# A change to a kernel

A Trainium2 kernel in raw Bass. Each change is traced through the code before it is run; then its result is given, and at the end why.

## The reference

~~~python
import numpy as np
import jax
import jax.numpy as jnp
def _softmax(x, axis=-1):
    return jax.nn.softmax(x, axis=axis)
def _gelu(x):
    return jax.nn.gelu(x, approximate=True)
def _silu(x):
    return jax.nn.silu(x)
def _sigmoid(x):
    return jax.nn.sigmoid(x)
def _layernorm(x, axis=-1, eps=1e-05):
    m = jnp.mean(x, axis=axis, keepdims=True)
    v = jnp.var(x, axis=axis, keepdims=True)
    return (x - m) / jnp.sqrt(v + eps)
def _scatter_add(tgt, idx, src, axis=0):
    return tgt.at[idx].add(src)
def _segment_sum(src, seg, n):
    return jax.ops.segment_sum(src, seg, n)
kernel_name = 'mk_macaron_d1_jaxref_r4_484ca6'
def setup_inputs(seed: int=0):
    np.random.seed(seed)
    _w = jnp.asarray
    def _L0_attn_setup():
        import jax, jax.numpy as jnp
        import numpy as np
        B, T, D = (4, 512, 256)
        H = 4
        K = D // H
        V = D // H
        M = 64
        GATE_LOGIT_NORMALIZER = 8.0
        NORM_EPS = 1e-05
        def _swish(x):
            return x * jax.nn.sigmoid(x)
        def _gsa_recurrence(q, k, v, s, g, scale):
            b, t, h, dk = q.shape
            dv = v.shape[-1]
            m = s.shape[-1]
            def step(carry, inp):
                hk, hv = carry
                q_t, k_t, v_t, s_t, g_t = inp
                ge = jnp.exp(g_t)
                hk = hk * ge[:, :, None, :] + k_t[..., :, None] * s_t[..., None, :]
                logits = jnp.einsum('bhk,bhkm->bhm', q_t * scale, hk)
                p = jax.nn.softmax(logits, axis=-1)
                hv = hv * ge[..., :, None] + s_t[..., :, None] * v_t[..., None, :]
                o_t = jnp.einsum('bhm,bhmv->bhv', p, hv)
                return ((hk, hv), o_t)
            init = (jnp.zeros((b, h, dk, m), q.dtype), jnp.zeros((b, h, m, dv), q.dtype))
            xs = tuple((jnp.moveaxis(a, 1, 0) for a in (q, k, v, s, g)))
            _, o = jax.lax.scan(step, init, xs)
            return jnp.moveaxis(o, 0, 1)
        key = jax.random.key(seed)
        ks = jax.random.split(key, 6)
        sc = lambda n: 1.0 / np.sqrt(n)
        return {'x': jax.random.normal(ks[0], (B, T, D), jnp.float32), 'Wq': jax.random.normal(ks[1], (D, H * K), jnp.float32) * sc(D), 'Wk': jax.random.normal(ks[2], (D, H * K), jnp.float32) * sc(D), 'Wv': jax.random.normal(ks[3], (D, H * V), jnp.float32) * sc(D), 'Wf': jax.random.normal(ks[4], (D, H * M), jnp.float32) * sc(D), 'g_norm_w': jnp.ones((V,), jnp.float32), 'Wo': jax.random.normal(ks[5], (H * V, D), jnp.float32) * sc(H * V)}
    _L0_attn_in = _L0_attn_setup()
    def _L0_ffn_setup():
        import jax, jax.numpy as jnp
        import numpy as np
        D_MODEL, D_FF, D2, DL = (256, 1024, 64, 64)
        D1 = D_FF // D2
        BATCH, SEQ = (2, 256)
        KERNEL_SCALE = D2 ** 0.5
        key = jax.random.key(seed)
        ks = jax.random.split(key, 7)
        xav = lambda k, shape, fan: jax.random.normal(k, shape, jnp.float32) * (2.0 / sum(fan)) ** 0.5
        x = jax.random.normal(ks[0], (BATCH, SEQ, D_MODEL), jnp.float32)
        m1 = xav(ks[1], (D_MODEL, DL), (D_MODEL, DL))
        m2 = xav(ks[2], (DL, D1, D2), (DL, D_FF))
        mb = jax.random.normal(ks[3], (D1, D2), jnp.float32)
        w1 = xav(ks[4], (D_MODEL, D1, D2), (D_MODEL, D_FF))
        w2 = xav(ks[5], (D2, D1, D_MODEL), (D_FF, D_MODEL)) * KERNEL_SCALE
        b2 = jax.random.normal(ks[6], (D_MODEL,), jnp.float32)
        return {'x': x, 'm1': m1, 'm2': m2, 'mb': mb, 'w1': w1, 'w2': w2, 'b2': b2}
    _L0_ffn_in = _L0_ffn_setup()
    _d = {'L0_attn_x': _L0_attn_in['x'], 'L0_attn_Wq': _L0_attn_in['Wq'], 'L0_attn_Wk': _L0_attn_in['Wk'], 'L0_attn_Wv': _L0_attn_in['Wv'], 'L0_attn_Wf': _L0_attn_in['Wf'], 'L0_attn_g_norm_w': _L0_attn_in['g_norm_w'], 'L0_attn_Wo': _L0_attn_in['Wo'], 'L0_ffn_m1': _L0_ffn_in['m1'], 'L0_ffn_m2': _L0_ffn_in['m2'], 'L0_ffn_mb': _L0_ffn_in['mb'], 'L0_ffn_w1': _L0_ffn_in['w1'], 'L0_ffn_w2': _L0_ffn_in['w2'], 'L0_ffn_b2': _L0_ffn_in['b2']}
    _x0 = _d['L0_attn_x']
    _d['L0_attn_x'] = jax.random.normal(jax.random.fold_in(jax.random.key(seed), 1), (32, 512, 256), dtype=_x0.dtype)
    del _x0
    return _d
def reference(L0_attn_x, L0_attn_Wq, L0_attn_Wk, L0_attn_Wv, L0_attn_Wf, L0_attn_g_norm_w, L0_attn_Wo, L0_ffn_m1, L0_ffn_m2, L0_ffn_mb, L0_ffn_w1, L0_ffn_w2, L0_ffn_b2):
    def _L0_attn_ref(x, Wq, Wk, Wv, Wf, g_norm_w, Wo):
        import jax, jax.numpy as jnp
        import numpy as np
        B, T, D = (4, 512, 256)
        H = 4
        K = D // H
        V = D // H
        M = 64
        GATE_LOGIT_NORMALIZER = 8.0
        NORM_EPS = 1e-05
        def _swish(x):
            return x * jax.nn.sigmoid(x)
        def _gsa_recurrence(q, k, v, s, g, scale):
            b, t, h, dk = q.shape
            dv = v.shape[-1]
            m = s.shape[-1]
            def step(carry, inp):
                hk, hv = carry
                q_t, k_t, v_t, s_t, g_t = inp
                ge = jnp.exp(g_t)
                hk = hk * ge[:, :, None, :] + k_t[..., :, None] * s_t[..., None, :]
                logits = jnp.einsum('bhk,bhkm->bhm', q_t * scale, hk)
                p = jax.nn.softmax(logits, axis=-1)
                hv = hv * ge[..., :, None] + s_t[..., :, None] * v_t[..., None, :]
                o_t = jnp.einsum('bhm,bhmv->bhv', p, hv)
                return ((hk, hv), o_t)
            init = (jnp.zeros((b, h, dk, m), q.dtype), jnp.zeros((b, h, m, dv), q.dtype))
            xs = tuple((jnp.moveaxis(a, 1, 0) for a in (q, k, v, s, g)))
            _, o = jax.lax.scan(step, init, xs)
            return jnp.moveaxis(o, 0, 1)
        b, t, d = x.shape
        q = _swish((x @ Wq).reshape(b, t, H, K))
        k = _swish((x @ Wk).reshape(b, t, H, K))
        v = (x @ Wv).reshape(b, t, H, V)
        f = jax.nn.log_sigmoid((x @ Wf).reshape(b, t, H, M)) / GATE_LOGIT_NORMALIZER
        s = 1.0 - jnp.exp(f)
        o = _gsa_recurrence(q, k, v, s, f, scale=K ** (-0.5))
        o = o * jax.lax.rsqrt(jnp.mean(o * o, axis=-1, keepdims=True) + NORM_EPS) * g_norm_w
        return o.reshape(b, t, H * V) @ Wo
    def _L0_ffn_ref(x, m1, m2, mb, w1, w2, b2):
        import jax, jax.numpy as jnp
        import numpy as np
        D_MODEL, D_FF, D2, DL = (256, 1024, 64, 64)
        D1 = D_FF // D2
        BATCH, SEQ = (2, 256)
        KERNEL_SCALE = D2 ** 0.5
        x_shape = x.shape
        xf = x.reshape(-1, x_shape[-1])
        d1 = w1.shape[1]
        lr = xf @ m1
        mask_logits = jnp.einsum('bl,lxy->bxy', lr, m2) + mb
        quant_mask = jnp.argmax(mask_logits, axis=-1)
        w1p = jnp.transpose(w1, (1, 2, 0))
        w2p = jnp.transpose(w2, (1, 0, 2))
        j = jnp.arange(d1)[None, :]
        w = w1p[j, quant_mask]
        mid = jnp.einsum('ai,aji->aj', xf, w)
        relu = jax.nn.relu(mid)
        v = w2p[j, quant_mask]
        res = jnp.einsum('ai,aij->aj', relu, v) + b2
        return res.reshape(x_shape)
    x = L0_attn_x
    x = x + 0.5 * _L0_ffn_ref(_layernorm(x, axis=-1), L0_ffn_m1, L0_ffn_m2, L0_ffn_mb, L0_ffn_w1, L0_ffn_w2, L0_ffn_b2)
    x = x + _L0_attn_ref(_layernorm(x, axis=-1), L0_attn_Wq, L0_attn_Wk, L0_attn_Wv, L0_attn_Wf, L0_attn_g_norm_w, L0_attn_Wo)
    x = x + 0.5 * _L0_ffn_ref(_layernorm(x, axis=-1), L0_ffn_m1, L0_ffn_m2, L0_ffn_mb, L0_ffn_w1, L0_ffn_w2, L0_ffn_b2)
    return x
_drawn_inputs = setup_inputs
def setup_inputs(seed=0):
    import zlib
    import numpy as np
    out = dict(_drawn_inputs(seed))
    spreads = {'L0_attn_g_norm_w': (1.0, 0.2)}
    factors = {'L0_attn_Wq': 8.0, 'L0_attn_Wk': 8.0}
    for name, (base, spread) in spreads.items():
        noise = np.random.default_rng([zlib.crc32(name.encode()), seed]).standard_normal(out[name].shape)
        drawn = base * np.exp(spread * noise) if base else spread * noise
        out[name] = jnp.asarray(drawn.astype(out[name].dtype))
    for name, factor in factors.items():
        out[name] = (out[name] * factor).astype(out[name].dtype)
    return out
~~~

## The kernel

This version passes the check below. Parts that the changes do not touch are left out, as marked.

~~~python
from contextlib import ExitStack
import concourse.bass as bass
from concourse import mybir
P = 128
class Tile:
    def __init__(self, n0, base, tiles, i=None, unroll=2):
        self.n = n0 if i is None else i * unroll + n0
        self.row = self.n - base
        self.slot = n0 % 2
        self.half = n0 // 2 if i is None else i * (unroll // 2) + n0 // 2
        self.ring = n0 % 4
        self.chunk = (n0 - base) % 4
        self.quarter = n0 // 4 if i is None else i * (unroll // 4) + n0 // 4
        self.seq = (n0 - base) // 4 if i is None else i * (unroll // 4) + (n0 - base) // 4
        self.last = base + tiles
    def has(self, lag):
        return not isinstance(self.n, int) or 0 <= self.n - lag < self.last
def after(eng, sem, tile, lag=0):
    if tile.has(lag):
        eng.wait_ge(sem, tile.n + (1 - lag))
def after_dma(eng, sems, tile, lag=0):
    if tile.has(lag):
        eng.wait_ge(sems[tile.slot], tile.half * 16 + 16 * (1 - lag // 2))
def after_ring_dma(eng, sems, tile, lag=0):
    if tile.has(lag):
        back, ring = divmod(tile.ring - lag, 4)
        eng.wait_ge(sems[ring], tile.quarter * 16 + 16 * (1 + back))
class Phase:
    def __init__(self, stages, tiles, base, unroll, longest_lag, starts_at, opening=None, closing=None):
        self.stages = [(*entry, 0)[:3] for entry in stages]
        self.tiles, self.base, self.unroll, self.starts_at = tiles, base, unroll, starts_at
        self.opening, self.closing = opening, closing
        low = min(o for _, o, _ in self.stages)
        high = max(o for _, o, _ in self.stages)
        self.first, self.end = -high, tiles - low
        self.loop_from = -(-(longest_lag - low) // unroll) * unroll
        self.trips = (tiles - high - self.loop_from) // unroll
        self.loop_to = self.loop_from + self.trips * unroll
    def step(self, s, i=None):
        if s == self.first and self.opening:
            self.opening()
        for stage, offset, extra in self.stages:
            if i is not None or 0 <= s + offset < self.tiles + extra:
                stage(Tile(self.base + s + offset, self.base, self.tiles, i, self.unroll))
        if s == self.end - 1 and self.closing:
            self.closing()
# ... lines 47 to 58 left out
def build(nc, a, out, tiles, d_model, d_ff, d2, d_low, heads):
    f32, f16, bf16 = mybir.dt.float32, mybir.dt.float16, mybir.dt.bfloat16
# ... lines 61 to 75 left out
    HD = d_model // heads
    PAIRS = d_model // P
    CHUNKS = 4
    GATE = 1.0 / 8.0
    QK_SCALE = float(HD) ** -0.5
    MIDDLE = P // 2
    ctx = ExitStack()
    with ctx:
        def sb(name, shape, dt=f32):
            return ctx.enter_context(nc.sbuf_tensor(name, shape, dt))
        def sem(name):
            return ctx.enter_context(nc.semaphore(name))
        def pair(name):
            return [sem(f"{name}0"), sem(f"{name}1")]
        def four(name):
            return [sem(f"{name}{r}") for r in range(4)]
# ... lines 92 to 103 left out
        eps_col = sb("eps_col", [P, 1])
        eps_sum_col = sb("eps_sum_col", [P, 1])
        ident32 = sb("ident32", [P, P])
# ... lines 107 to 114 stand in the diff
        x_res = sb("x_res", [P, 2, d_model])
        x_out = sb("x_out", [P, 2, d_model])
        step = sb("step", [P, GROUPS, d2 + 2], bf16)
        low_h1 = sb("low_h1", [P, 2, P], f16)
        low_hl = sb("low_hl", [P, 2, P], f16)
        runmax = sb("runmax", [P, d_ff])
# ... lines 121 to 126 stand in the diff
        loaded = {n: sem(f"loaded_{n}") for n in names + ["b2", "wqkfv", "wo", "g"]}
        mb_rows_placed = sem("mb_rows_placed")
# ... lines 129 to 154 left out
            def stats(self, dve, t, made=None):
                after(dve, self.centred, t, lag=2)
                after(dve, self.var_eps_made, t, lag=2)
                if made is None:
                    after_dma(dve, self.loaded, t)
                else:
                    after(dve, made, t)
                nc.vector.bn_stats(self.stats_sb[:, t.slot], self.x[:, t.slot]).then_inc(self.stats_made, 1)
# ... lines 163 to 166 left out
            def centre(self, pool, t):
                after(pool, self.moments_made, t)
                nc.gpsimd.tensor_tensor(self.var_eps[:, t.slot], self.moments[:, t.slot, 1:2], eps_col[:, 0:1],
                                        ALU.add).then_inc(self.var_eps_made, 1)
                after(pool, self.var_eps_made, t)
                after(pool, self.low_made, t, lag=2)
                nc.gpsimd.tensor_tensor(self.rstd[:, t.slot], self.var_eps[:, t.slot], minus_half[:, 0:1],
                                        ALU.pow).then_inc(self.rstd_made, 1)
                nc.gpsimd.tensor_tensor(self.xc[:, t.slot], self.x[:, t.slot],
                                        self.moments[:, t.slot, 0:1].broadcast_to([P, d_model]), ALU.subtract
                                        ).then_inc(self.centred, 1)
# ... lines 178 to 188 left out
            def turn(self, sp, t, read):
                if isinstance(t.n, int):
                    after(sp, self.low_made, t)
                    after(sp, read, t, lag=4)
                sp.dma_start_transpose(self.xT_hl[:, t.ring].rearrange("p n k t -> p (n k) t"),
                                       self.xn_hl[:, t.slot].rearrange("p n d -> p (n d)")
                                       ).then_inc(self.xT_turned[t.ring], 16)
        norm = Norm("ffn", x_in)
        norm2 = Norm("att", x_out)
        with ExitStack() as staging:
# ... lines 199 to 255 left out
            def make_attention_consts(pool):
# ... lines 257 to 266 left out
                nc.gpsimd.memset(half_f[:, :], 1.0).then_inc(masks_zeroed, 1)
                pool.wait_ge(masks_zeroed, 3)
                nc.gpsimd.affine_select(out=half_f[:, :], in_=half_f[:, :], compare_op=ALU.is_ge,
# ... lines 270 to 277 stand in the diff
                nc.gpsimd.tensor_scalar(ramp16[:, :], tri_f[:, :], GATE, None, ALU.mult).then_inc(masks_made, 1)
                nc.gpsimd.memset(own_head[:, :], 0.0).then_inc(masks_zeroed, 1)
                pool.wait_ge(masks_zeroed, 4)
                for h in range(P // HD):
                    nc.gpsimd.memset(own_head[h * HD:(h + 1) * HD, h * HD:(h + 1) * HD], 1.0
# ... lines 283 to 289 stand in the diff
                nc.scalar.activation(m2_high2[:, :], m2_f[:, :], ACT.Copy, scale=S_LOW).then_inc(highs_made, 1)
            def round_up(act):
                act.wait_ge(loaded["w1"], 16)
                nc.scalar.activation(w1_hl[:, 0], w1_f[:, :, :], ACT.Copy, scale=S_UP).then_inc(highs_made, 1)
            def round_down(act):
                act.wait_ge(loaded["w2"], 32)
                nc.scalar.activation(w2_hl[:, 0], w2_f[:, :, :], ACT.Copy, scale=S_DOWN).then_inc(highs_made, 1)
                act.wait_ge(loaded["b2"], 16)
                nc.scalar.activation(half_b2[:, :], b2_f[:, :], ACT.Copy, scale=0.5).then_inc(highs_made, 1)
            def round_attention(act):
                act.wait_ge(loaded["wqkfv"], 64)
                nc.scalar.activation(wqkfv_hl[:, 0], wqkfv_f[:, :, :, :].rearrange("p k n d -> p k (n d)"),
                                     ACT.Copy, scale=S_ATT).then_inc(highs_made, 1)
                act.wait_ge(wo_scaled, 1)
                nc.scalar.activation(wo_hl[:, 0], wo_f[:, :, :], ACT.Copy, scale=S_ATT).then_inc(highs_made, 1)
# ... lines 305 to 357 left out
        def first_only(prepare, eng):
            def stage(t):
                if isinstance(t.n, int) and t.n == 0:
                    prepare(eng)
            return stage
        def ffn_phase(src, dst, base, starts_at, low_ps, res_ps, projected=None):
# ... lines 364 to 366 left out
            D = d_model
# ... lines 368 to 373 left out
            def on_sync(sp):
                def load_residual(t):
                    after(sp, out_made, t, lag=2)
                    sp.dma_start(x_res[:, t.slot], src_t[t.row]).then_inc(res_loaded[t.slot], 16)
                def store(t):
                    after(sp, out_made, t)
                    sp.dma_start(dst_t[t.row], x_out[:, t.slot]).then_inc(out_stored[t.slot], 16)
# ... lines 381 to 387 stand in the diff
                    else:
                        for s in range(2):
                            sp.wait_ge(att_stored[s], 16 * 16)
                def finish_stores():
# ... lines 392 to 404 stand in the diff
                return Phase(stages, tiles, base, UNROLL, LONGEST_LAG, starts_at, begin, finish_stores)
            def on_gpsimd(pool):
                def add_bias(t):
                    if is_first(t):
                        pool.wait_ge(highs_made, 5)
                    after_dma(pool, res_loaded, t)
# ... lines 411 to 418 stand in the diff
            def on_scalar(act):
# ... lines 420 to 424 left out
                def low_high(t):
                    after(act, low_done, t)
                    after(act, logits_done, t, lag=2)
# ... lines 428 to 453 stand in the diff
            def on_vector(dve):
                groups = runmax[:, :].rearrange("p (g d) -> p g d", g=GROUPS)
                def first_max(t):
# ... lines 457 to 460 left out
                    nc.vector.tensor_tensor_scan(runmax[:, :], restart[:, :], logits_ps[:, :], FLOOR,
                                                 ALU.add, ALU.max).then_inc(runmax_made, 1)
# ... lines 463 to 474 left out
                def mid_low(t):
                    after(dve, mid_high_made, t)
                    nc.vector.scalar_tensor_tensor(midT_hl[:, t.slot, 1], mid_ps[t.slot], 0.0,
                                                   midT_hl[:, t.slot, 0], ALU.max,
                                                   ALU.subtract).then_inc(mid_low_made, 1)
                def low_low(t):
                    after(dve, low_high_made, t)
                    nc.vector.tensor_tensor(low_hl[d_low:P, t.slot], low_ps[d_low:P, :],
                                            low_hl[d_low:P, t.slot], ALU.subtract).then_inc(low_low_made, 1)
                def finish(t):
# ... lines 485 to 489 left out
                    nc.vector.scalar_tensor_tensor(x_out[:, t.slot],
                                                   res_ps, FFN_SCALE,
                                                   x_res[:, t.slot], ALU.mult, ALU.add).then_inc(out_made, 1)
                def low_of_x1(t):
# ... lines 494 to 501 stand in the diff
                              (lambda t: norm.low(dve, t), 4), (first_only(rest_of_low_rank_out, dve), 4),
                              (first_only(rest_of_up, dve), 3), (mid_low, 0), (low_low, 2), (first_max, 1),
# ... lines 504 to 507 left out
                stages = [(finish, -2), (lambda t: norm.stats(dve, t), 5), (low_low, 2), (first_max, 1),
# ... lines 509 to 511 left out
            def on_tensor(pe):
# ... lines 513 to 606 left out
                if in_first:
                    stages = [(up, 0), (pick, 0), (project_vf, -5), (low_rank, 2), (mask_logits, 1),
                              (project_qk, -5), (down, -1)]
                else:
                    stages = [(mask_logits, 1), (low_rank, 2), (up, 0), (pick, 0), (down, -1)]
                return Phase(stages, tiles, base, UNROLL, LONGEST_LAG, starts_at)
            return on_sync, on_gpsimd, on_scalar, on_vector, on_tensor
        def attention_phase(src, projected, dst, starts_at):
# ... lines 615 to 617 left out
            D = d_model
            fb = sb
            bank_G, bank_T, bank_state, bank_pair = bank(0), bank(1), bank(2), bank(3, 2)
            bank_logits, bank_PtT, bank_o = bank(5), bank(6), bank(7)
            L_ps, col_ps = bank_logits[:, 0:D], bank_logits[:, D:D + PAIRS]
            o_ps, out_ps = bank_o[:, 0:D], bank_o[:, D:2 * D]
            PtT_ps = bank_PtT[:, 0:D]
# ... lines 625 to 636 stand in the diff
            decay_own = fb("decay_own", [P, 4, D])
            decay_col = fb("decay_col", [P, 4, PAIRS])
            St = fb("St", [P, 4, D])
# ... lines 640 to 653 left out
            o_sum_eps = fb("o_sum_eps", [P, 2, heads])
            o_rms = fb("o_rms", [P, 2, heads])
# ... lines 656 to 662 stand in the diff
                return ap.rearrange("p (h m) -> p h m", h=heads)
            def pairs_of(ap):
# ... lines 665 to 667 left out
            LATER = range(1, CHUNKS)
            EARLIER = range(0, CHUNKS - 1)
            def after_chunk(eng, sem, t, counted, lag=0):
                chunk = (t.chunk - lag) % CHUNKS
                if chunk in counted and t.has(lag):
                    seq = t.seq + (t.chunk - lag) // CHUNKS
                    eng.wait_ge(sem, seq * len(counted) + chunk - counted[0] + 1)
            def after_last_chunk(eng, sem, t, counted, lag):
                if (t.chunk - lag) % CHUNKS not in counted:
# ... lines 677 to 688 stand in the diff
                def store(t):
                    after(sp, S["att_res_added"], t)
                    sp.dma_start(dst_t[t.row], x_out[:, t.slot]).then_inc(att_stored[t.slot], 16)
                def turn_o(t):
                    if isinstance(t.n, int):
                        after(sp, S["o_low_made"], t)
                    sp.dma_start_transpose(oT[:, t.slot].rearrange("p n k t -> p (n k) t"),
                                           o_hl[:, t.slot].rearrange("p n d -> p (n d)")
                                           ).then_inc(oT_turned[t.ring], 16)
# ... lines 698 to 714 stand in the diff
                    if t.chunk:
                        after_chunk(pool, S["decay_rows_made"], t, LATER)
                        after_chunk(pool, S["Hk_made"], t, LATER, lag=4)
                        nc.gpsimd.tensor_tensor(
                            pairs_of(decay_own[:, t.ring]), pairs_of(decay_rows[:, t.ring]),
                            own_head[:, :].rearrange("p (a c) -> p a c", a=1).broadcast_to([P, PAIRS, P]),
                            ALU.mult).then_inc(S["decay_own_made"], 1)
                def weight(t):
                    after(pool, S["prob_made"], t)
                    after(pool, S["PtT_done"], t, lag=2)
                    nc.gpsimd.tensor_tensor(Pt[:, t.slot], prob[:, t.slot], expG[:, t.ring],
                                            ALU.mult).then_inc(S["Pt_made"], 1)
                def rms(t):
                    after(pool, S["o_sum_made"], t)
                    nc.gpsimd.tensor_tensor(o_sum_eps[:, t.slot], o_sum[:, t.slot],
                                            eps_sum_col[:, :].broadcast_to([P, heads]),
                                            ALU.add).then_inc(S["o_sum_eps_made"], 1)
# ... lines 732 to 734 left out
                                            ALU.pow).then_inc(S["o_rms_made"], 1)
                    after(pool, S["o_rms_made"], t)
# ... lines 737 to 766 stand in the diff
                    nc.scalar.activation(expnG[:, t.slot], G_ps, ACT.Exp, scale=-1.0
                                         ).then_inc(S["expnG_made"], 1)
                    after(act, S["Pt_made"], t, lag=4)
                    nc.scalar.activation(expG[:, t.ring], G_ps, ACT.Exp).then_inc(S["expG_made"], 1)
# ... lines 771 to 778 left out
                def evacuate_T(t):
# ... lines 780 to 784 left out
                def softmax_exp(t):
# ... lines 786 to 788 left out
                    for h in range(heads):
                        cols = slice(h * HD, (h + 1) * HD)
                        last = nc.scalar.activation(prob[:, t.slot, cols], logit[:, t.slot, cols], ACT.Exp,
                                                    bias=minus_top[:, t.slot, h:h + 1],
                                                    accum_out=total[:, t.slot, h:h + 1])
                    last.then_inc(S["prob_made"], 1)
                def evacuate_PtT(t):
                    after(act, S["PtT_done"], t)
                    after(act, S["o_done"], t, lag=2)
                    nc.scalar.activation(PtT[:, t.slot], pairs_of(PtT_ps), ACT.Copy).then_inc(S["PtT_made"], 1)
                def square(t):
# ... lines 800 to 803 left out
                def o_high(t):
                    after(act, S["o_norm_made"], t)
# ... lines 806 to 827 stand in the diff
                    if isinstance(t.n, int) and t.n == 0:
# ... lines 829 to 897 left out
                def o_low(t):
                    after(dve, S["o_high_made"], t)
                    nc.vector.tensor_tensor(o_hl[:, t.slot, 1], o_norm[:, t.slot], o_hl[:, t.slot, 0],
                                            ALU.subtract).then_inc(S["o_low_made"], 1)
                def finish(t):
                    after(dve, S["proj_done"], t)
                    after_dma(dve, res_loaded, t)
                    after_dma(dve, att_stored, t, lag=2)
                    nc.vector.scalar_tensor_tensor(x_out[:, t.slot], out_ps, HD ** 0.5 / S_ATT,
# ... lines 907 to 913 stand in the diff
                def is_first(t):
                    return isinstance(t.n, int) and t.n == 0
                def transpose_kSt(t):
# ... lines 917 to 921 left out
                    for n, rows in enumerate((qkv[:, t.ring, 1], St[:, t.ring])):
                        for a in range(PAIRS):
                            at = (n * PAIRS + a) * P
                            last = nc.tensor.transpose(bank_T[:, at:at + P], rows[:, a * P:(a + 1) * P],
                                                       ident32[:, :])
                    last.then_inc(S["T_done"], 1)
                def head_products(which, left, right, done):
                    for z in range(2):
                        rows = slice(z * HD, (z + 1) * HD)
# ... lines 931 to 973 left out
                def update_states(t):
                    if t.chunk < CHUNKS - 1:
                        after_last_chunk(pe, S["state_sum_made"], t, EARLIER, lag=1)
                        k, v = qkv[:, t.ring, 1], qkv[:, t.ring, 2]
                        for n, (left, right) in enumerate(((k, St[:, t.ring]), (St[:, t.ring], v))):
                            for a in range(PAIRS):
                                cols = slice(a * P, (a + 1) * P)
                                at = (n * PAIRS + a) * P
                                last = nc.tensor.matmul(bank_state[:, at:at + P], left[:, cols], right[:, cols],
                                                        start=True, stop=True)
                        last.then_inc(S["update_done"], 1)
                def log_gate_sums(t):
# ... lines 986 to 1016 stand in the diff
                        pe.wait_ge(highs_made, 7)
# ... lines 1018 to 1023 left out
                def transpose_Pt(t):
                    after(pe, S["Pt_made"], t)
                    after(pe, S["PtT_made"], t, lag=1)
                    for a in range(PAIRS):
                        last = nc.tensor.transpose(PtT_ps[:, a * P:(a + 1) * P], Pt[:, t.slot, a * P:(a + 1) * P],
                                                   ident32[:, :])
                    last.then_inc(S["PtT_done"], 1)
# ... lines 1031 to 1034 left out
            return on_sync, on_gpsimd, on_scalar, on_vector, on_tensor
        res_loaded, out_stored, att_stored = pair("res_loaded"), pair("out_stored"), pair("att_stored")
# ... lines 1037 to 1044 stand in the diff
            "inv_total_made", "Pt_made", "PtT_done", "PtT_made",
            "update_done", "state_sum_made", "Hk_made", "Hv_made",
# ... lines 1047 to 1052 left out
        unpicked_made, mid_picked = sem("unpicked_made"), sem("mid_picked")
        mid_high_made, mid_low_made = sem("mid_high_made"), sem("mid_low_made")
# ... lines 1055 to 1064 stand in the diff
        sync_3, gpsimd_3, scalar_3, vector_3, tensor_3 = ffn_phase(
            x2, out, tiles, SECOND_AT, bank(0)[:, 0:P], bank(7)[:, 0:d_model])
# ... lines 1067 to 1101 left out
    tokens, d_model = arrays["in_L0_attn_x"].shape
# ... lines 1103 to 1108 left out
~~~

## The check

Each version is built for the chip and then run in the instruction-level simulator with its race detector on. The run must end, and the outputs must be finite and agree with the reference within bounds. A version can fail by a data race, a semaphore race, a deadlock, NaN or inf, wrong values, a read of memory that it has not written, or a refusal by the build. The simulator fills memory that was never written with NaN and refuses most reads of bytes that still belong to an earlier tile.

## Change 1, to the kernel above

~~~diff
--- before.py
+++ after.py
@@ -107,8 +107,7 @@
         wqkfv_hl = sb("wqkfv_hl", [P, 2, KD, 4 * d_model], f16)
         wo_hl = sb("wo_hl", [P, 2, KD, d_model], f16)
         ramp16 = sb("ramp16", [P, P], f16)
-        late16 = sb("late16", [P, P], f16)
-        early16 = sb("early16", [P, P], f16)
+        ones16 = sb("ones16", [P, P], f16)
         causal = sb("causal", [P, P])
         own_head = sb("own_head", [P, P])
         x_in = sb("x_in", [P, 2, d_model])
@@ -121,6 +120,10 @@
         unpicked = sb("unpicked", [P, 2, d_ff], bf16)
         midT_hl = sb("midT_hl", [P, 2, 2, KF, P], f16)
         qkvf_out = sb("qkvf_out", [P, 2, 4, d_model])
+        absgate = sb("absgate", [P, 2, d_model])
+        lnone = sb("lnone", [P, 2, d_model])
+        logsig = sb("logsig", [P, 2, d_model])
+        gates_out = sb("gates_out", [P, 2, 4, d_model], f16)
         att_x_res = sb("att_x_res", [P, 2, d_model])
         att_x_out = sb("att_x_out", [P, 2, d_model])
         names = ["w1", "w2", "m1", "m2", "mb"]
@@ -270,8 +273,7 @@
                                         fill=0.0, base=MIDDLE - 1, pattern=[[0, P]],
                                         channel_multiplier=-1).then_inc(masks_made, 1)
                 pool.wait_ge(masks_made, 3)
-                nc.gpsimd.tensor_scalar(early16[:, :], half_f[:, :], GATE, None, ALU.mult)
-                nc.gpsimd.tensor_scalar(late16[:, :], half_f[:, :], -GATE, GATE, ALU.mult, ALU.add)
+                nc.gpsimd.memset(ones16[:, :], GATE)
                 nc.gpsimd.tensor_tensor(tri_f[:, :], causal[:, :], half_f[:, :],
                                         ALU.subtract).then_inc(masks_made, 1)
                 pool.wait_ge(masks_made, 4)
@@ -283,7 +285,7 @@
                                      ).then_inc(masks_made, 1)
                 pool.wait_ge(masks_made, MASKS)
             def round_low_rank(act):
-                nc.scalar.preload_act_table_set("silu_and_others")
+                nc.scalar.preload_act_table_set("natural_log_exp_and_others")
                 act.wait_ge(loaded["m1"], 32)
                 nc.scalar.activation(m1_hl[:, 0], m1_f[:, :, :], ACT.Copy, scale=S_LOW).then_inc(highs_made, 1)
                 act.wait_ge(loaded["m2"], 32)
@@ -381,7 +383,10 @@
                 def store_projected(t):
                     after(sp, vf_scaled, t)
                     after(sp, swish_made, t)
-                    sp.dma_start(projected[t.row], qkvf_out[:, t.slot]).then_inc(qkvf_stored[t.slot], 16)
+                    sp.dma_start(projected[t.row], qkvf_out[:, t.slot, 0:3]).then_inc(qkvf_stored[t.slot], 16)
+                def store_gates(t):
+                    after(sp, S["gate_low"], t)
+                    sp.dma_start(gates_by_tile[t.row], gates_out[:, t.slot]).then_inc(gates_stored[t.slot], 16)
                 def begin():
                     if in_first:
                         load_low_rank_in(sp)
@@ -392,13 +397,15 @@
                     for s in range(2):
                         if in_first:
                             sp.wait_ge(qkvf_stored[s], 16 * tiles // 2)
+                            sp.wait_ge(gates_stored[s], 16 * tiles // 2)
                         sp.wait_ge(out_stored[s], 16 * (base + tiles) // 2)
                 if in_first:
                     stages = [(lambda t: norm.load(sp, t, src_t), 6), (first_only(load_up, sp), 5),
                               (load_residual, 0), (store, -2),
                               (lambda t: norm.turn(sp, t, mid_picked), 3), (first_only(load_down, sp), 3),
                               (first_only(load_attention, sp), 2),
-                              (lambda t: norm2.turn(sp, t, qk_projected), -4), (store_projected, -6)]
+                              (lambda t: norm2.turn(sp, t, qk_projected), -4), (store_projected, -6),
+                              (store_gates, -8)]
                 else:
                     stages = [(lambda t: norm.load(sp, t, src_t), 6), (load_residual, 0), (store, -2),
                               (lambda t: norm.turn(sp, t, mid_picked), 3)]
@@ -411,8 +418,13 @@
                     nc.gpsimd.tensor_tensor(x_res[:, t.slot], x_res[:, t.slot], half_b2[:, :],
                                             ALU.add).then_inc(res_biased, 1)
                 stages = [(add_bias, -1), (lambda t: norm.centre(pool, t), 5)]
+                def gate_low(t):
+                    after(pool, S["gate_high"], t)
+                    nc.gpsimd.tensor_tensor(gates_out[:, t.slot, 1], logsig[:, t.slot], gates_out[:, t.slot, 0],
+                                            ALU.subtract).then_inc(S["gate_low"], 1)
                 if in_first:
-                    stages += [(lambda t: norm2.centre(pool, t), -2), (first_only(make_attention_consts, pool), 0)]
+                    stages += [(lambda t: norm2.centre(pool, t), -2), (gate_low, -7),
+                               (first_only(make_attention_consts, pool), 0)]
                     return Phase(stages, tiles, base, UNROLL, LONGEST_LAG, starts_at,
                                  lambda: make_ffn_consts(pool))
                 return Phase(stages, tiles, base, UNROLL, LONGEST_LAG, starts_at)
@@ -428,26 +440,41 @@
                     nc.scalar.activation(low_hl[:, t.slot], low_ps, ACT.Copy).then_inc(low_high_made, 1)
                     nc.scalar.activation(low_h1[0:d_low, t.slot], low_ps[0:d_low, :],
                                          ACT.Copy).then_inc(low_h1_made, 1)
-                def is_late(t, rows):
-                    return isinstance(t.n, int) and t.row >= tiles - rows
                 def swish(t):
-                    if is_late(t, ROWS_BESIDE_ATTENTION - 1):
-                        nc.scalar.preload_act_table_set("silu_and_others")
+                    nc.scalar.preload_act_table_set("silu_and_others")
                     after(act, qk_projected, t)
                     nc.scalar.activation(qkvf_out[:, t.slot, 0:2], qkvf_ps[:, :].rearrange("p (n d) -> p n d", n=2),
                                          ACT.Silu, scale=1.0 / S_ATT).then_inc(swish_made, 1)
-                    if is_late(t, ROWS_BESIDE_ATTENTION):
-                        nc.scalar.preload_act_table_set("natural_log_exp_and_others")
+                    nc.scalar.preload_act_table_set("natural_log_exp_and_others")
+                def gate_softplus(t):
+                    after(act, vf_scaled, t)
+                    nc.scalar.activation(absgate[:, t.slot], qkvf_out[:, t.slot, 3], ACT.Abs
+                                         ).then_inc(S["gate_abs"], 1)
+                    after(act, S["gate_abs"], t)
+                    nc.scalar.activation(absgate[:, t.slot], absgate[:, t.slot], ACT.Exp, scale=-1.0
+                                         ).then_inc(S["gate_exp"], 1)
+                    after(act, S["gate_exp"], t)
+                    after(act, S["gate_logsig"], t, lag=2)
+                    nc.scalar.activation(lnone[:, t.slot], absgate[:, t.slot], ACT.Ln, bias=1.0
+                                         ).then_inc(S["gate_ln"], 1)
+                def gate_high(t):
+                    after(act, S["gate_logsig"], t)
+                    after_dma(act, gates_stored, t, lag=2)
+                    nc.scalar.activation(keep_of(gates_out[:, t.slot]), logsig[:, t.slot], ACT.Exp, scale=GATE)
+                    nc.scalar.activation(gates_out[:, t.slot, 0], logsig[:, t.slot], ACT.Copy
+                                         ).then_inc(S["gate_high"], 1)
                 def scale_vf(t):
                     after(act, vf_projected, t)
                     after_dma(act, qkvf_stored, t, lag=2)
+                    after(act, S["gate_logsig"], t, lag=2)
                     nc.scalar.activation(qkvf_out[:, t.slot, 2:4], qkvf_ps[:, :].rearrange("p (n d) -> p n d", n=2),
                                          ACT.Copy, scale=1.0 / S_ATT).then_inc(vf_scaled, 1)
                 high = (lambda t: norm.high(act, t), 4)
                 if in_first:
                     stages = [high, (first_only(round_up, act), 3), (lambda t: norm2.high(act, t), -3),
                               (mid_high, 0), (scale_vf, -5), (low_high, 2), (first_only(round_down, act), 2),
-                              (swish, -5), (first_only(round_attention, act), -1)]
+                              (swish, -5), (gate_softplus, -5), (gate_high, -6),
+                              (first_only(round_attention, act), -1)]
                     return Phase(stages, tiles, base, UNROLL, LONGEST_LAG, starts_at,
                                  lambda: round_low_rank(act))
                 return Phase([high, (low_high, 2), (mid_high, 0)], tiles, base, UNROLL, LONGEST_LAG, starts_at)
@@ -494,8 +521,13 @@
                     after(dve, norm.stats_made, t, lag=-8)
                     after(dve, norm2.stats_made, t, lag=-1)
                     norm2.low(dve, t)
+                def gate_logsig(t):
+                    after(dve, S["gate_ln"], t)
+                    after(dve, S["gate_low"], t, lag=2)
+                    nc.vector.scalar_tensor_tensor(logsig[:, t.slot], qkvf_out[:, t.slot, 3], 0.0, lnone[:, t.slot],
+                                                   ALU.min, ALU.subtract).then_inc(S["gate_logsig"], 1)
                 if in_first:
-                    stages = [(finish, -2), (lambda t: norm.stats(dve, t), 5),
+                    stages = [(finish, -2), (gate_logsig, -6), (lambda t: norm.stats(dve, t), 5),
                               (lambda t: norm2.stats(dve, t, out_made), -2), (low_of_x1, -3),
                               (lambda t: norm.aggregate(dve, t), 5), (lambda t: norm2.aggregate(dve, t), -2),
                               (first_only(rest_of_low_rank_in, dve), 5), (first_only(first_parts_of_bias, dve), 5),
@@ -625,12 +657,8 @@
             G_ps, decay_ps = bank_G[:, 0:D], bank_G[:, D:2 * D]
             pair_ps = bank_pair[:, :].rearrange("p (z b c) -> p z b c", z=2, b=2)
             qkv = fb("qkv", [P, 4, 3, D])
-            gate = fb("gate", [P, 4, D])
-            absgate = fb("absgate", [P, 2, D])
-            lnone = fb("lnone", [P, 2, D])
-            logsig = fb("logsig", [P, 2, D])
-            gate_hl = fb("gate_hl", [P, 4, 2, D], f16)
-            keep = fb("keep", [P, 4, D])
+            gates = fb("gates", [P, 4, 4, D], f16)
+            mixed = fb("mixed", [P, 4, 2, D], f16)
             expG = fb("expG", [P, 4, D])
             expnG = fb("expnG", [P, 2, D])
             decay_rows = fb("decay_rows", [P, 4, D])
@@ -656,7 +684,8 @@
             o_norm = fb("o_norm", [P, 2, D])
             o_hl = fb("o_hl", [P, 2, 2, D], f16)
             oT = fb("oT", [P, 2, 2, KD, P], f16)
-            gate_loaded, qkv_loaded = four("gate_loaded"), four("qkv_loaded")
+            gates_loaded, mixed_loaded, qkv_loaded = four("gates_loaded"), four("mixed_loaded"), four("qkv_loaded")
+            mixed_rows = gates_d[MIDDLE:tiles * P - MIDDLE].rearrange("(t p) n d -> t p n d", p=P)
             res_loaded, x_res, x_out = pair("att_res_loaded"), att_x_res, att_x_out
             oT_turned = four("oT_turned")
             def heads_of(ap):
@@ -677,12 +706,17 @@
                     lag += 1
                 after_chunk(eng, sem, t, counted, lag)
             def on_sync(sp):
-                def load_gate(t):
-                    after(sp, S["gate_logsig"], t, lag=4)
-                    sp.dma_start(gate[:, t.ring], projected[t.row, :, 3]).then_inc(gate_loaded[t.ring], 16)
+                def load_gates(t):
+                    after(sp, S["St_made"], t, lag=4)
+                    sp.dma_start(gates[:, t.ring], gates_by_tile[t.row]).then_inc(gates_loaded[t.ring], 16)
+                def load_mixed(t):
+                    if t.chunk:
+                        after_chunk(sp, S["decay_col_done"], t, LATER, lag=4)
+                        sp.dma_start(mixed[:, t.ring], mixed_rows[t.row - 1, :, 0:2]
+                                     ).then_inc(mixed_loaded[t.ring], 16)
                 def load_qkv(t):
                     after(sp, S["o_done"], t, lag=4)
-                    sp.dma_start(qkv[:, t.ring], projected[t.row, :, 0:3]).then_inc(qkv_loaded[t.ring], 16)
+                    sp.dma_start(qkv[:, t.ring], projected[t.row]).then_inc(qkv_loaded[t.ring], 16)
                 def load_residual(t):
                     after(sp, S["att_res_added"], t, lag=2)
                     sp.dma_start(x_res[:, t.slot], src_t[t.row]).then_inc(res_loaded[t.slot], 16)
@@ -698,17 +732,15 @@
                 def begin():
                     for s in range(2):
                         sp.wait_ge(qkvf_stored[s], 16 * 16)
+                        sp.wait_ge(gates_stored[s], 16 * 16)
                         sp.wait_ge(out_stored[s], 16 * 16)
                 def finish_stores():
                     for s in range(2):
                         sp.wait_ge(att_stored[s], 16 * tiles // 2)
-                return Phase([(load_residual, -4), (load_qkv, 2), (load_gate, 6), (store, -5), (turn_o, -3)],
+                return Phase([(load_residual, -4), (load_qkv, 2), (load_gates, 4), (load_mixed, 4), (store, -5),
+                              (turn_o, -3)],
                              tiles, base, UNROLL, LONGEST_LAG, starts_at, begin, finish_stores)
             def on_gpsimd(pool):
-                def gate_low(t):
-                    after(pool, S["gate_high"], t)
-                    nc.gpsimd.tensor_tensor(gate_hl[:, t.ring, 1], logsig[:, t.slot], gate_hl[:, t.ring, 0],
-                                            ALU.subtract).then_inc(S["gate_low"], 1)
                 def is_first(t):
                     return isinstance(t.n, int) and t.n == 0
                 def own_decay(t):
@@ -737,30 +769,9 @@
                     after(pool, S["o_low_made"], t, lag=2)
                     nc.gpsimd.tensor_tensor(heads_of(o_norm[:, t.slot]), heads_of(o_raw[:, t.slot]),
                                             per_head(o_rms[:, t.slot]), ALU.mult).then_inc(S["o_norm_made"], 1)
-                return Phase([(rms, -2), (weight, 0), (gate_low, 4), (own_decay, 2)],
+                return Phase([(rms, -2), (weight, 0), (own_decay, 2)],
                              tiles, base, UNROLL, LONGEST_LAG, starts_at)
             def on_scalar(act):
-                def gate_abs(t):
-                    after_ring_dma(act, gate_loaded, t)
-                    nc.scalar.activation(absgate[:, t.slot], gate[:, t.ring], ACT.Abs
-                                         ).then_inc(S["gate_abs"], 1)
-                def gate_softplus(t):
-                    after(act, S["gate_abs"], t)
-                    nc.scalar.activation(absgate[:, t.slot], absgate[:, t.slot], ACT.Exp, scale=-1.0
-                                         ).then_inc(S["gate_exp"], 1)
-                    after(act, S["gate_exp"], t)
-                    after(act, S["gate_logsig"], t, lag=2)
-                    nc.scalar.activation(lnone[:, t.slot], absgate[:, t.slot], ACT.Ln, bias=1.0
-                                         ).then_inc(S["gate_ln"], 1)
-                def gate_high(t):
-                    after(act, S["gate_logsig"], t)
-                    after(act, S["G_done"], t, lag=3)
-                    after_chunk(act, S["decay_col_done"], t, LATER, lag=3)
-                    nc.scalar.activation(gate_hl[:, t.ring, 0], logsig[:, t.slot], ACT.Copy
-                                         ).then_inc(S["gate_high"], 1)
-                    after(act, S["St_made"], t, lag=4)
-                    nc.scalar.activation(keep[:, t.ring], logsig[:, t.slot], ACT.Exp, scale=GATE
-                                         ).then_inc(S["keep_made"], 1)
                 def exp_sums(t):
                     after(act, S["G_done"], t)
                     after(act, S["St_made"], t, lag=2)
@@ -806,22 +817,15 @@
                     after_ring_dma(act, oT_turned, t, lag=2)
                     nc.scalar.activation(o_hl[:, t.slot, 0], o_norm[:, t.slot], ACT.Copy
                                          ).then_inc(S["o_high_made"], 1)
-                return Phase([(evacuate_PtT, -1), (evacuate_T, 1), (square, -2), (gate_abs, 4),
-                               (gate_softplus, 4), (softmax_exp, 0), (o_high, -2),
-                               (gate_high, 4), (exp_sums, 2)],
+                return Phase([(evacuate_PtT, -1), (evacuate_T, 1), (square, -2),
+                               (softmax_exp, 0), (o_high, -2), (exp_sums, 2)],
                              tiles, base, UNROLL, LONGEST_LAG, starts_at)
             def on_vector(dve):
-                def gate_logsig(t):
-                    after(dve, S["gate_ln"], t)
-                    after(dve, S["gate_low"], t, lag=2)
-                    after(dve, S["keep_made"], t, lag=2)
-                    nc.vector.scalar_tensor_tensor(logsig[:, t.slot], gate[:, t.ring], 0.0, lnone[:, t.slot],
-                                                   ALU.min, ALU.subtract).then_inc(S["gate_logsig"], 1)
                 def make_St(t):
                     after(dve, S["expnG_made"], t)
-                    after(dve, S["keep_made"], t)
+                    after_ring_dma(dve, gates_loaded, t)
                     after(dve, S["o_done"], t, lag=4)
-                    nc.vector.scalar_tensor_tensor(St[:, t.ring], keep[:, t.ring], 1.0, expnG[:, t.slot],
+                    nc.vector.scalar_tensor_tensor(St[:, t.ring], keep_of(gates[:, t.ring]), 1.0, expnG[:, t.slot],
                                                    ALU.subtract, ALU.mult, reverse0=True
                                                    ).then_inc(S["St_made"], 1)
                 def mask_AB(t):
@@ -907,7 +911,7 @@
                                                    x_res[:, t.slot], ALU.mult, ALU.add
                                                    ).then_inc(S["att_res_added"], 1)
                 return Phase([(divide_o, -2), (decay_Hv, 0), (sum_squares, -2), (scale_logits, 0),
-                               (gate_logsig, 4), (mask_AB, 1, 2), (finish, -5), (add_states, 0), (decay_Hk, 1), (o_low, -2),
+                               (mask_AB, 1, 2), (finish, -5), (add_states, 0), (decay_Hk, 1), (o_low, -2),
                                (invert_totals, 0), (make_St, 2)],
                              tiles, base, UNROLL, LONGEST_LAG, starts_at)
             def on_tensor(pe):
@@ -986,31 +990,26 @@
                     if is_first(t):
                         pe.wait_ge(masks_made, MASKS)
                         pe.wait_ge(out_made, tiles)
-                    after(pe, S["gate_low"], t)
+                    after_ring_dma(pe, gates_loaded, t)
                     after(pe, S["expG_made"], t, lag=1)
                     after_last_chunk(pe, S["decay_rows_made"], t, LATER, lag=1)
-                    now = gate_hl[:, t.ring]
-                    past = gate_hl[:, (t.ring - 1) % 4]
                     for part in range(2):
-                        last = nc.tensor.matmul(G_ps, ramp16[:, :], now[:, part],
+                        last = nc.tensor.matmul(G_ps, ramp16[:, :], gates[:, t.ring, part],
                                                 start=(part == 0), stop=(part == 1))
                     if t.chunk:
-                        terms = [(late16, past), (early16, now)]
-                        for n, (ones, gates) in enumerate(terms):
-                            for part in range(2):
-                                last = nc.tensor.matmul(decay_ps, ones[:, :], gates[:, part],
-                                                        start=(n == 0 and part == 0), stop=(n == 1 and part == 1))
+                        after_ring_dma(pe, mixed_loaded, t)
+                        for part in range(2):
+                            last = nc.tensor.matmul(decay_ps, ones16[:, :], mixed[:, t.ring, part],
+                                                    start=(part == 0), stop=(part == 1))
                     last.then_inc(S["G_done"], 1)
                     if t.chunk:
                         after(pe, S["logit_made"], t, lag=2)
                         after_last_chunk(pe, S["decay_col_made"], t, LATER, lag=1)
                         for a in range(PAIRS):
-                            for n, (ones, gates) in enumerate(terms):
-                                for part in range(2):
-                                    last = nc.tensor.matmul(col_ps[:, a:a + 1],
-                                                            gates[:, part, a * P:(a + 1) * P], ones[:, 0:1],
-                                                            start=(n == 0 and part == 0),
-                                                            stop=(n == 1 and part == 1))
+                            for part in range(2):
+                                last = nc.tensor.matmul(col_ps[:, a:a + 1],
+                                                        mixed[:, t.ring, part, a * P:(a + 1) * P], ones16[:, 0:1],
+                                                        start=(part == 0), stop=(part == 1))
                         last.then_inc(S["decay_col_done"], 1)
                 def project_out(t):
                     if is_first(t):
@@ -1037,8 +1036,11 @@
         qk_projected, vf_projected = sem("qk_projected"), sem("vf_projected")
         swish_made, vf_scaled = sem("swish_made"), sem("vf_scaled")
         qkvf_stored, qkvf_ps = pair("qkvf_stored"), bank(7)
+        gates_stored = pair("gates_stored")
+        def keep_of(gates):
+            return gates[:, 2:4].rearrange("p n d -> p (n d)").bitcast(f32)
         S = {n: sem(n) for n in (
-            "gate_abs", "gate_exp", "gate_ln", "gate_logsig", "gate_high", "gate_low", "keep_made",
+            "gate_abs", "gate_exp", "gate_ln", "gate_logsig", "gate_high", "gate_low",
             "G_done", "expG_made", "expnG_made", "decay_rows_made", "decay_own_made",
             "decay_col_done", "decay_col_made", "St_made", "T_done", "T_made",
             "A_done", "B_done", "AB_masked", "L_done", "logit_made", "minus_top_made", "prob_made",
@@ -1055,10 +1057,11 @@
         res_done, res_biased, out_made = sem("res_done"), sem("res_biased"), sem("out_made")
         x1 = nc.dram_tensor("x1", [tiles * P, d_model], f32, kind="Internal").ap()
         x2 = nc.dram_tensor("x2", [tiles * P, d_model], f32, kind="Internal").ap()
-        projected = nc.dram_tensor("projected", [tiles, P, 4, d_model], f32, kind="Internal").ap()
+        projected = nc.dram_tensor("projected", [tiles, P, 3, d_model], f32, kind="Internal").ap()
+        gates_d = nc.dram_tensor("gates_d", [tiles * P, 4, d_model], f16, kind="Internal").ap()
+        gates_by_tile = gates_d.rearrange("(t p) n d -> t p n d", p=P)
         ATTENTION_AT = tiles + 3
         SECOND_AT = ATTENTION_AT + tiles + 3
-        ROWS_BESIDE_ATTENTION = tiles + 5 - (ATTENTION_AT - 4)
         sync_1, gpsimd_1, scalar_1, vector_1, tensor_1 = ffn_phase(
             a["x"], x1, 0, 0, bank(0)[:, d_model:d_model + P], bank(0)[:, 0:d_model], projected)
         sync_2, gpsimd_2, scalar_2, vector_2, tensor_2 = attention_phase(x1, projected, x2, ATTENTION_AT)
~~~

### Trace

1. Hunks, in order.
- `late16`/`early16` become `ones16`.
- `absgate`, `lnone`, `logsig` become early tensors, and `gates_out` [P,2,4,D] f16 is added.
- One memset replaces two mask operations; the first table preload changes.
- `store_projected` sends three parts. `store_gates` (-8) is new, and the closing wait adds `gates_stored`.
- `gate_low` (-7, Pool), `gate_softplus` (-5) and `gate_high` (-6, scalar), and `gate_logsig` (-6, vector) move to the first FFN. `scale_vf` gains a wait.
- Attention loses `gate`, `gate_hl`, `keep` and gains `gates`, `mixed` with ring semaphores. `load_gates` and `load_mixed` are at 4.
- `make_St` reads `keep_of(gates)`. `log_gate_sums` uses `gates` and `mixed` in the same G, decay and column PSUM areas.
- `keep_made` and `ROWS_BESIDE_ATTENTION` go; `gates_stored`, `keep_of` and `gates_d` arrive; `projected` shrinks to three parts.

2. Is the mixed sum the same? `half_f` is 1 for p<=63 (`base=MIDDLE - 1`). The old `early16` was GATE on rows 0..63 of now, and `late16` GATE on rows 64..127 of past. `gates_d[64 : tiles*128-64]` row block `t.row - 1` starts at token 128*t.row-64: exactly those rows. `ones16` holds 0.125, exact in f16. Row 1 reads tokens 64..191. With 128 tiles, row 127 uses block 126, the last of 127. Values agree.

3. Is `ones16` written before use? The memset precedes the Pool `tri_f` operation that increments `masks_made`, and PE's first trip waits for `MASKS`. The increment count is unchanged. The `GATE` memset has no increment itself; the Pool cores each take instructions in order, and a later instruction's completion covers all cores, so its semaphore covers the memset.

4. Scalar and vector, first trips. Tile 0: `scale_vf` and `gate_softplus` at step 5; Abs, Exp and Ln each wait for 1 on the previous increment, so the same-engine reads are fenced. `gate_logsig` at step 6 waits `gate_ln`>=1. `gate_high` at step 6 waits `gate_logsig`>=1. `gate_low` runs at 7 and `store_gates` at 8. No read precedes its writer.

5. Slot reuse, tile 2 (slot 0). `scale_vf` overwrites part 3 of `qkvf_out`: `after(act, S["gate_logsig"], t, lag=2)` gives >=1, and tile 0's Abs is earlier in the chain. `lnone` has the same wait. `logsig` waits `gate_low`>=1, which follows `gate_high` and both its reads. `gates_out` waits `gates_stored[0]` >= 1*16. Pool's write to part 1 comes after `gate_high`, so it inherits this. The keep Exp has no increment, but the Copy behind it on the FIFO engine carries one.

6. Can the new waits cycle? At step s scalar `gate_high` (tile s-6) needs the store of tile s-8, last in sync's step s. Sync's step s needs `out_made` for tile s-2, from vector `finish`, first in vector step s and fed by PE and Pool work of s-1. Vector `gate_logsig` at s needs `gate_ln` from s-1 and `gate_low` of tile s-8 from s-1. Nothing depends on scalar's gate_high of step s within step s except `gate_low` at s+1. No cycle in the middle.

7. The tail beside attention. With 128 tiles attention starts at 131; sync's first loads fall at 127. The printed ordering within a combined step is missing (lines 47 to 58). With either phase first on all engines, step 133 has `gate_high` of tile 127 waiting for the store of tile 125, in sync step 133. Attention work there waits for `o_done` tile 0, whose `evacuate_PtT` is at scalar step 132. It unwinds backwards, with no loop. Vector's `make_St` 0 at 129 needs scalar's `exp_sums` 0 at 129, behind `gate_high` 123, which needs `gate_logsig` 123, before `make_St` if FFN is first and unneeded otherwise.

8. DRAM reads. `begin` waits 256 on each `gates_stored` and `qkvf_stored`: rows 0..31. The FFN closing at step 135 waits 16*64 on each. Through step 135 loads reach row 8. Everything later follows the full wait. Covered on both parities.

9. Ring reuse. `load_gates` tile 4 waits `St_made`>=1; that follows `expnG`, `G_done` and thus both PE reads. `load_mixed` tile 5: chunk 1, seq 1, lag 4 gives seq 0, value 0*3+1-1+1=1 on `decay_col_done`, which follows the decay matmuls too. `mixed_loaded[1]` at tile 5 waits 32 = two loads; ring 0 is never loaded nor awaited. Each ring semaphore has one DMA in flight.

10. Removed waits. The old `gate_high` guards protected `gate_hl` and `keep`, both now gone. `expnG` and `expG` keep their `St_made` lag 2 and `Pt_made` lag 4. `St` keeps `o_done` lag 4. PE still waits `out_made` for bank 0. Bank 7's guard for `o_ps` is in left-out lines.

11. Loop ends. Vector, Pool and scalar attention have high 2: loop end at most 126, and with a four-multiple unroll 124, so global 255; the second FFN opens at 257 on vector. Sync: 255 against 256. First-FFN sync now ends at 136, before attention's loop, provided `LONGEST_LAG` covers 4 (its value is left out).

12. Space. Attention peak: -256 -12288 +8192 +4096 +4096 = +3840 bytes per partition. While staging is live: +6144 +4096 -256 = +9984. Totals cannot be formed. Semaphores rise by five.

13. Operands. `keep_of` takes parts 2..3: 512 f16 = 256 f32, offset 1024 bytes in a 2048-byte slot, aligned. Each keep survives as fp32. Question: the DMA carries those bytes typed f16, and the low halfword of an fp32 near 0.9 can have exponent bits all ones, an f16 NaN or inf pattern. A same-dtype copy moves bits unchanged, and no arithmetic reads parts 2 and 3 as f16; PE reads `part` 0 and 1 only. Whether the simulator's checks on copies look at this is not stated; the risk stays open, not a shown fault.

14. Table sets. Per the Trainium skill's ScalarE page, a function missing from the active set gives wrong results. `swish` loads silu and then natural-log-exp on every trip; Exp and Ln follow inside the latter, and the Trainium skill lists both there. By the same page, Abs is cheap filler in every set. `round_low_rank` opens with the same set.

15. Weighing: ordering, counts, values and the half-tile view all hold. The riskiest access is the fp32 keep carried in an f16 tensor; the producing write is ordered by `after(sp, S["gate_low"], t)` and the read by `after_ring_dma(dve, gates_loaded, t)`. The remaining doubts are a finite check on that copy and unseen space. A pass is forecast.

Verdict before the run: it passes the check (chance of passing: 69 in 100).

### Result

The version produced NaN or inf.

~~~text
NonfiniteError: gates_out has 959 nan elements, 0.731658935546875%
~~~

## Trying a fix

Step 13 of the trace left this open: the fp32 keep travels typed f16. The message's total is 959 / 0.00731658935546875 = 131072 = 128*4*256, one slot of `gates_out`. The 959 NaNs are near 1/32 of its 32768 low halfwords. A repair needs DMAs typed f32, where pairs of finite f16 stay finite.

~~~diff
--- before.py
+++ after.py
@@ -387,5 +387,6 @@
                 def store_gates(t):
                     after(sp, S["gate_low"], t)
-                    sp.dma_start(gates_by_tile[t.row], gates_out[:, t.slot]).then_inc(gates_stored[t.slot], 16)
+                    sp.dma_start(gates_by_tile[t.row], words_of(gates_out[:, t.slot])
+                                 ).then_inc(gates_stored[t.slot], 16)
                 def begin():
                     if in_first:
@@ -686,5 +687,5 @@
             oT = fb("oT", [P, 2, 2, KD, P], f16)
             gates_loaded, mixed_loaded, qkv_loaded = four("gates_loaded"), four("mixed_loaded"), four("qkv_loaded")
-            mixed_rows = gates_d[MIDDLE:tiles * P - MIDDLE].rearrange("(t p) n d -> t p n d", p=P)
+            mixed_rows = gates_d[MIDDLE:tiles * P - MIDDLE].rearrange("(t p) w -> t p w", p=P)
             res_loaded, x_res, x_out = pair("att_res_loaded"), att_x_res, att_x_out
             oT_turned = four("oT_turned")
@@ -709,9 +710,10 @@
                 def load_gates(t):
                     after(sp, S["St_made"], t, lag=4)
-                    sp.dma_start(gates[:, t.ring], gates_by_tile[t.row]).then_inc(gates_loaded[t.ring], 16)
+                    sp.dma_start(words_of(gates[:, t.ring]), gates_by_tile[t.row]
+                                 ).then_inc(gates_loaded[t.ring], 16)
                 def load_mixed(t):
                     if t.chunk:
                         after_chunk(sp, S["decay_col_done"], t, LATER, lag=4)
-                        sp.dma_start(mixed[:, t.ring], mixed_rows[t.row - 1, :, 0:2]
+                        sp.dma_start(words_of(mixed[:, t.ring]), mixed_rows[t.row - 1, :, 0:D]
                                      ).then_inc(mixed_loaded[t.ring], 16)
                 def load_qkv(t):
@@ -1038,6 +1040,8 @@
         qkvf_stored, qkvf_ps = pair("qkvf_stored"), bank(7)
         gates_stored = pair("gates_stored")
+        def words_of(parts):
+            return parts.rearrange("p n d -> p (n d)").bitcast(f32)
         def keep_of(gates):
-            return gates[:, 2:4].rearrange("p n d -> p (n d)").bitcast(f32)
+            return words_of(gates[:, 2:4])
         S = {n: sem(n) for n in (
             "gate_abs", "gate_exp", "gate_ln", "gate_logsig", "gate_high", "gate_low",
@@ -1059,6 +1063,6 @@
         x2 = nc.dram_tensor("x2", [tiles * P, d_model], f32, kind="Internal").ap()
         projected = nc.dram_tensor("projected", [tiles, P, 3, d_model], f32, kind="Internal").ap()
-        gates_d = nc.dram_tensor("gates_d", [tiles * P, 4, d_model], f16, kind="Internal").ap()
-        gates_by_tile = gates_d.rearrange("(t p) n d -> t p n d", p=P)
+        gates_d = nc.dram_tensor("gates_d", [tiles * P, 2 * d_model], f32, kind="Internal").ap()
+        gates_by_tile = gates_d.rearrange("(t p) w -> t p w", p=P)
         ATTENTION_AT = tiles + 3
         SECOND_AT = ATTENTION_AT + tiles + 3
~~~

The store and both loads now name 4-byte words on both sides. The keep is then read as the fp32 it is, and a pair of finite f16 cannot have all eight fp32 exponent bits set. Bytes, offsets, space and semaphore counts stay as they were, and PE still reads parts 0 and 1 as f16. The risks are the bitcast view as a DMA operand and an ordering fault in attention that the early stop hid. Chance of passing: 82 in 100.

The patched version passed the check.

The run confirms that no check fires once `words_of` types the store and both loads f32; the patched version was not run on a chip. The bytes, offsets and order stay as they were, and only the dtype under which the DMAs and `gates_d` name them changes, so the patch only quiets the check and gives up nothing. "A repair needs DMAs typed f32" is too strong: separate f16 and f32 tensors, each with its own transfer, would keep the types apart too. No run tested the `mixed` hunk alone.

## Why change 1 failed

The deciding rule, read from the message's element count and from the passing run: values are tested for NaN by the dtype under which an access reads them, and a plain DMA copy counts as such a read. Before the change the keep lived in its own fp32 tensor `keep` and crossed no DMA, and the gate was stored and loaded as fp32.

The Trainium skill's DMA page calls the default operation a memcpy and, float32r apart, needs a cast only between different dtypes. By that, a chip would carry the keeps intact; not run.

The trace in hindsight. Step 13 reached the cause and then let it go. It noted that whether the checks look at copies "is not stated" and called this "not a shown fault". Step 15 kept it as a doubt yet forecast a pass. The assumption was that only arithmetic reads matter.

The printed check lists "NaN or inf" as a failure of its own, beside "wrong values", and the f16 declaration stands beside a store of the whole slot. A rough count would have settled the size: with one low halfword in 32 bad, the first stored tile was practically certain to contain some if copies are checked.

The other numbers hold on recount: the half-tile rows, waits of 256 for rows 0..31, +3840 and +9984 bytes, and five more semaphores. The patched version leaves them as they are, and its pass showed no other fault.

To carry over. When two dtypes share one buffer, read every byte by the dtype of each access, plain DMA copies included, and estimate how often a NaN pattern arises. Finite f16 pairs are safe when read as fp32; fp32 values read as f16 are not.
